# A change to a kernel

A Trainium2 kernel in raw Bass. Each change is traced through the code before it is run; then its result is given, and at the end why.

## The inputs

From the reference program:

~~~python
kernel_name = 'mk_lm_tower_d1_tok_ids256_r4_63e016'
~~~

The reference program's inputs, by name, type and shape:

~~~text
x: int32 [8, 512]
L0_tok_E0: float32 [25000, 75]
L0_tok_E1: float32 [25000, 75]
L0_tok_W0: float32 [75, 64]
L0_tok_b0: float32 [64]
L0_tok_W1: float32 [75, 64]
L0_tok_b1: float32 [64]
L0_tok_Wa: float32 [64, 1]
L0_tok_ba: float32 [1]
L0_attn_Q: float32 [8, 32, 64]
L0_attn_K: float32 [8, 32, 64]
L0_attn_VO: float32 [8, 64, 64]
L0_ffn_W1: float32 [64, 256]
L0_ffn_b1: float32 [256]
L0_ffn_Wg: float32 [256, 8]
L0_ffn_bg: float32 [8]
L0_ffn_Wd: float32 [8, 256, 64]
L0_ffn_bd: float32 [8, 64]
~~~

## The kernel

This version passes the check below. Parts that the changes do not touch are left out, as marked.

~~~python
from contextlib import ExitStack
import numpy as np
import concourse.bass as bass
from concourse import mybir
FP32 = mybir.dt.float32
FP32R = mybir.dt.float32r
INT32 = mybir.dt.int32
ALU = mybir.AluOpType
ACT = mybir.ActivationFunctionType
AX = mybir.AxisListType
B, T, C = 8, 512, 64
EMB = 75
H, R = 8, 32
HID, NE = 256, 8
P = 128
J = T // P
HG = P // R
G = H // HG
M = HID // P
NT = H * J
PAIRS = H // 2
PT = 2 * J
GR = 2 * PAIRS
QUAD = NT // GR
LEAD = 4
S_BANKS, ST_BANKS, SH_BANKS = 3, 2, 2
P_BUFS = 2 * QUAD
VOW = 2 * C + 2
EW = C + 1
EPS = 1e-5
EXP_LN = "natural_log_exp_and_others"
QO, KO, FO, WCOLS = 0, 256, 512, 768
FIRST, LAST = -17, GR * B + 15
BEFORE = (
    ("y1", 16), ("x_t", -8), ("vo30", 9), ("vo31", 9), ("e0_t", -14), ("e1_t", -14), ("vo00", 3), ("vo01", 3),
    ("x2_t", 12), ("row3", 4), ("vo10", 5), ("vo11", 5), ("row0", -2), ("vo20", 7), ("vo21", 7))
BEHIND = (
    ("row1", 0), ("q0", -8), ("k0", -8), ("y2", 17), ("row2", 2), ("y3", 18), ("p0", -13), ("p1", -13),
    ("q1", -4), ("k1", -4), ("hid0", 13), ("hid1", 13), ("gate", 14), ("y0", 15))
OTHERS = {
    "gather": -16, "logits": -12, "alpha": -11, "blend": -11, "moments0": -10, "power0": -10, "normal0": -9, "xa": -9,
    "moments1": 10, "power1": 10, "normal1": 11, "route": 15, "out": 20}
OTHERS.update({f"stack{h}": h - 6 for h in range(H)})
OTHERS.update({f"{name}{p}": 2 * p + at for name, at in (("parts", -2), ("shift", -2), ("ctx", 2), ("acc", 3)) for p in range(PAIRS)})
OTHERS.update({f"mix{j}": 16 + j for j in range(J)})
WHEN = {**dict(BEFORE + BEHIND), **OTHERS}
MOVED = {}
def due(s, name):
    return [b for b in range(B) if GR * b + WHEN[name] + MOVED.get((name, b), 0) == s]
def claims(s, table):
    return [(name, b) for name, _ in table for b in due(s, name)]
CLAIMS = [use for s in range(FIRST, LAST) for table in (BEFORE, BEHIND) for use in claims(s, table)]
PLACE = {use: n for n, use in enumerate(CLAIMS)}
LINKS = {"alpha": 3, "ln1": 4, "ln2": 4, "gate": 7}
def lm_tower(nc, tokens, emb, emb_WB, wa_row, ba_col, weights, vo, vo_last, fb1, Wg, bg_bd, WdT, out):
    ctx = ExitStack()
    with ctx:
        def sb(name, shape, dt=FP32):
            return ctx.enter_context(nc.sbuf_tensor(name, shape, dt))
        def pb(name):
            return ctx.enter_context(nc.psum_tensor(name, [P, 512], FP32))
        def sem(name):
            return ctx.enter_context(nc.semaphore(name))
# ... lines 64 to 83 left out
        rows_t = sb("rows_t", [EMB + 1, 2, T])
        proj_s = sb("proj_s", [P, J, 2, EW])
        lw = sb("lw", [P, J * 2, C])
        logit = sb("logit", [P, J, 2])
        lmax = sb("lmax", [P, J])
        alpha = sb("alpha", [P, J, 2])
        lsum = sb("lsum", [P, J])
        h_all = sb("h_all", [P, B, J, C])
# ... lines 92 to 98 left out
        xa = [sb(f"xa{n}", [P, J, C]) for n in range(2)]
        raw_q = [sb(f"raw_q{g}", [P, 2, T], FP32R) for g in range(G)]
        raw_k = [sb(f"raw_k{g}", [P, 2, T], FP32R) for g in range(G)]
        qst = [sb(f"qst{n}", [3 * R + 2, H, T], FP32R) for n in range(2)]
        kst = [sb(f"kst{n}", [3 * R + 2, H, T], FP32R) for n in range(2)]
# ... lines 104 to 110 left out
        zsum = sb("zsum", [P, J, C])
        h1 = [sb(f"h1{n}", [P, J, C]) for n in range(2)]
# ... lines 113 to 127 left out
        ctx_ps = pb("ctx_ps")
        sh_ps = [pb(f"sh_ps{n}") for n in range(SH_BANKS)]
        def bank(name, b):
            return sh_ps[PLACE[name, b] % SH_BANKS]
        emb_loaded, w_loaded, vo_loaded, late_loaded = sem("emb_loaded"), sem("w_loaded"), sem("vo_loaded"), sem("late_loaded")
        w_split, vox_ready, ident_ready, const_ready = sem("w_split"), sem("vox_ready"), sem("ident_ready"), sem("const_ready")
        ones_ready = sem("ones_ready")
        idx_loaded, idx_rest = sem("idx_loaded"), sem("idx_rest")
        rows_loaded = [sem(f"rows_loaded{j}") for j in range(J)]
        filled = {name: sem(f"filled_{name}") for name, _ in BEFORE + BEHIND}
        emptied = {name: sem(f"emptied_{name}") for name, _ in BEFORE + BEHIND}
        high_ready = {f"{w}{g}": sem(f"high_ready_{w}{g}") for w in "qk" for g in range(G)}
        wa_ready, alpha_in, alpha_exp, alpha_ready = sem("wa_ready"), sem("alpha_in"), sem("alpha_exp"), sem("alpha_ready")
        mixed, h_ready = sem("mixed"), sem("h_ready")
# ... lines 142 to 145 left out
        stacked = [sem(f"stacked{h}") for h in range(H)]
        s_done, max_done = sem("s_done"), sem("max_done")
        high_shift, shift_ready = sem("high_shift"), sem("shift_ready")
        shift_stored = [sem(f"shift_stored{p}") for p in range(PAIRS)]
        st_done, p_done, pv_done, ctx_read = sem("st_done"), sem("p_done"), sem("pv_done"), sem("ctx_read")
        rden_ready, zsum_ready, acc_done = sem("rden_ready"), sem("zsum_ready"), sem("acc_done")
        gate_in, gate_exp, coef_ready = sem("gate_in"), sem("gate_exp"), sem("coef_ready")
        res_ready, out_stored = sem("res_ready"), [sem(f"out_stored{n}") for n in range(2)]
        mix_step, tail_step, tail_mixed = sem("mix_step"), sem("tail_step"), sem("tail_mixed")
        link_sem = {name: sem(f"link_{name}") for name in LINKS}
        STACK = 6 * 16
        block = ctx.enter_context(nc.Block())
        def at_least(eng, sema, value):
            if value > 0:
                eng.wait_ge(sema, value)
        def stack_part(eng, b, h, dst, src, parts):
            g, r = h // HG, (h % HG) * R
            for slot, part in enumerate(parts):
                eng.dma_start(dst[b % 2][slot * R:(slot + 1) * R, h, :].bitcast(FP32),
                              src[g][r:r + R, part, :].bitcast(FP32)).then_inc(stacked[h], 16)
        def stack_queries(eng, b, h):
            eng.wait_ge(emptied[f"q{h // HG}"], b + 1)
            at_least(eng, st_done, NT * (b - 2) + PT * (h // 2 + 1))
            at_least(eng, s_done, NT * (b - 1) + J * (h + 1))
            stack_part(eng, b, h, qst, raw_q, (0, 1, 0))
        def stack_keys(eng, b, h):
            eng.wait_ge(emptied[f"k{h // HG}"], b + 1)
            at_least(eng, st_done, NT * (b - 2) + PT * (h // 2 + 1))
            at_least(eng, s_done, NT * (b - 1) + J * (h + 1))
            stack_part(eng, b, h, kst, raw_k, (0, 0, 1))
        def store_shift(sp, b, p):
            sp.wait_ge(emptied[f"row{p}"], b + 1)
            at_least(sp, st_done, NT * (b - 2) + PT * (p + 1))
            for part in range(2):
                sp.dma_start(qst[b % 2][3 * R + part:3 * R + part + 1, 2 * p:2 * p + 2, :].bitcast(FP32).rearrange("o h (c q) -> o (h c) q", q=P),
                             shift_t[p % 2][part * PT:(part + 1) * PT, :].bitcast(FP32)).then_inc(shift_stored[p], 16)
        def store_out(sp, b):
            if b == B - 1:
                sp.wait_ge(res_ready, J * b + J // 2)
                sp.wait_ge(tail_mixed, J // 2)
            else:
                sp.wait_ge(res_ready, J * (b + 1))
            sp.dma_start(out[b, :, :].rearrange("(p j) c -> p (j c)", j=J), res[b % 2][:, :, :].rearrange("p j c -> p (j c)")).then_inc(out_stored[b % 2], 16)
        @block.sync
        def _(sp):
            sp.dma_start(idx[:, 0, :], tokens[0, :].rearrange("(p j) -> p j", j=J)).then_inc(idx_loaded, 16)
            sp.dma_start(emb_w[:, :, 0:C], emb_WB).then_inc(emb_loaded, 16)
            sp.dma_start(wa[:, :], wa_row.to_broadcast([EMB + 1, C])).then_inc(emb_loaded, 16)
            sp.dma_start(ba[:, :], ba_col).then_inc(emb_loaded, 16)
            for half_ in range(2):
                sp.dma_start(w_raw[half_ * C:(half_ + 1) * C, :], weights).then_inc(w_loaded, 16)
            sp.dma_start(idx[:, 1:B, :], tokens[1:B, :].rearrange("b (p j) -> p b j", j=J)).then_inc(idx_rest, 16)
            sp.dma_start(vo_raw[:, :, :], vo).then_inc(vo_loaded, 16)
            for half_ in range(2):
                sp.dma_start(vo_base[half_ * C:(half_ + 1) * C, :, :].rearrange("d p c -> d (p c)"), vo_last[half_:half_ + 1, :].to_broadcast([C, PAIRS * C])).then_inc(vo_loaded, 16)
            sp.dma_start(fb1_s[:, :], fb1).then_inc(late_loaded, 16)
            sp.dma_start(wg[:, :, :], Wg.rearrange("(m p) e -> p m e", p=P)).then_inc(late_loaded, 16)
            sp.dma_start(bg_bd_s[:, :], bg_bd.to_broadcast([P, NE + NE * C])).then_inc(late_loaded, 16)
            sp.dma_start(wd[:, :, :], WdT.rearrange("(m p) f -> p m f", p=P)).then_inc(late_loaded, 16)
            for s in range(FIRST, LAST):
                for h in range(H):
                    for b in due(s, f"stack{h}"):
                        stack_queries(sp, b, h)
                        if b > 0:
                            stack_keys(sp, b, h)
                for p in range(PAIRS):
                    for b in due(s, f"shift{p}"):
                        store_shift(sp, b, p)
                for b in due(s, "out"):
                    store_out(sp, b)
            for n in range(2):
                sp.wait_ge(out_stored[n], 16 * (B // 2))
        EMB_ALL, W_ALL, VO_ALL, LATE_ALL = 16 * 3, 16 * 2, 16 * 3, 16 * 4
        GP = nc.gpsimd
        def gather(pool, b):
            pool.wait_ge(idx_loaded if b == 0 else idx_rest, 16)
            at_least(pool, filled["e1_t"], b - 1)
            for j in range(J):
                GP.indirect_dma_start(out=rows[b % 2][:, j, :], out_offset=None, in_=emb,
                                      in_offset=bass.IndirectOffsetOnAxis(ap=idx[:, b, j:j + 1], axis=0)
                                      ).then_inc(rows_loaded[j], 16)
        def mix_embeddings(pool, b):
            pool.wait_ge(alpha_ready, b + 1)
            aflat = alpha[:, :, :].rearrange("p j n -> p (j n)").unsqueeze(2).to_broadcast([P, 2 * J, C])
            GP.tensor_tensor(lw[:, :, :], proj_s[:, :, :, 0:C].rearrange("p j n c -> p (j n) c"), aflat, ALU.mult).then_inc(mixed, 1)
            pool.wait_ge(mixed, b + 1)
            w4 = lw[:, :, :].rearrange("p (j n) c -> p j n c", n=2)
            GP.tensor_tensor(h_all[:, b, :, :], w4[:, :, 0, :], w4[:, :, 1, :], ALU.add).then_inc(h_ready, 1)
        def inverse_std(pool, b, n):
            pool.wait_ge(var_ready[n], b + 1)
            GP.tensor_tensor(rstd[n][:, :], var[n][:, :], half[:, :], ALU.pow).then_inc(rstd_ready[n], 1)
        def copy_x(pool, b):
            pool.wait_ge(link_sem["ln1"], LINKS["ln1"] * b + 3)
            at_least(pool, pv_done, NT // 2 * (b - 1))
            GP.tensor_copy(xa[b % 2][:, :, 0:C - 1], sq[0][:, :, 0:C - 1]).then_inc(xa_ready, 1)
        def accumulate_heads(pool, b, p):
            pool.wait_ge(emptied[f"vo{p}0"], b + 1)
            pool.wait_ge(emptied[f"vo{p}1"], b + 1)
            zp = z[p % 2]
            at_least(pool, acc_done, PAIRS * b + p)
            GP.tensor_tensor(zsum[:, :, :], zp[:, :, 0, :], zp[:, :, 1, :], ALU.add).then_inc(zsum_ready, 1)
            pool.wait_ge(zsum_ready, PAIRS * b + p + 1)
            if p == 0:
                at_least(pool, res_ready, J * (b - 1))
                before = h_all[:, b, :, :]
            else:
                before = h1[b % 2][:, :, :]
            GP.tensor_tensor(h1[b % 2][:, :, :], before, zsum[:, :, :], ALU.add).then_inc(acc_done, 1)
        def mix(pool, b, j):
            last = b == B - 1
            if last and j % 2:
                return
            pool.wait_ge(emptied[f"y{j}"], b + 1)
            pool.wait_ge(coef_ready, b + 1)
            before = J * b + (j // 2 if last else j)
            k = 4 * before
            if j == 0:
                at_least(pool, out_stored[b % 2], 16 * (b // 2))
            at_least(pool, res_ready, before)
            cb = coef[b % 2][:, j, :].unsqueeze(2).to_broadcast([P, NE, C])
            GP.tensor_tensor(yc[:, :, :], yb[:, j % 2, :, :], cb, ALU.mult).then_inc(mix_step, 1)
            pool.wait_ge(mix_step, k + 1)
            GP.tensor_tensor(yc[:, 0:4, :], yc[:, 0:4, :], yc[:, 4:8, :], ALU.add).then_inc(mix_step, 1)
            pool.wait_ge(mix_step, k + 2)
            GP.tensor_tensor(yc[:, 0:2, :], yc[:, 0:2, :], yc[:, 2:4, :], ALU.add).then_inc(mix_step, 1)
            pool.wait_ge(mix_step, k + 3)
            GP.tensor_tensor(yc[:, 0, :], yc[:, 0, :], yc[:, 1, :], ALU.add).then_inc(mix_step, 1)
            pool.wait_ge(mix_step, k + 4)
            GP.tensor_tensor(res[b % 2][:, j, :], yc[:, 0, :], h1[b % 2][:, j, :], ALU.add).then_inc(res_ready, 1)
        @block.gpsimd
        def _(pool):
            GP.memset(ident[:, :], 0.0).then_inc(ident_ready, 1)
            pool.wait_ge(ident_ready, 1)
            GP.affine_select(out=ident[:, :], in_=ident[:, :], compare_op=ALU.not_equal, fill=1.0, base=0,
                             pattern=[[-1, P]], channel_multiplier=1).then_inc(ident_ready, 1)
            GP.iota(rank[:, :], pattern=[[-1, NE]], base=NE, channel_multiplier=0,
                    allow_small_or_imprecise_dtypes=True).then_inc(const_ready, 1)
            GP.memset(half[:, :], -0.5).then_inc(const_ready, 1)
            pool.wait_ge(const_ready, 2)
            GP.memset(rows_t[C:EMB + 1, :, :], 1.0).then_inc(const_ready, 1)
            for s in range(FIRST, LAST):
                for j in range(J):
                    for b in due(s, f"mix{j}"):
                        mix(pool, b, j)
                for b in due(s, "power0"):
                    inverse_std(pool, b, 0)
                for b in due(s, "power1"):
                    inverse_std(pool, b, 1)
                for b in due(s, "xa"):
                    copy_x(pool, b)
                for p in range(PAIRS):
                    for b in due(s, f"acc{p}"):
                        accumulate_heads(pool, b, p)
                for b in due(s, "blend"):
                    mix_embeddings(pool, b)
                for b in due(s, "gather"):
                    gather(pool, b)
        AC = nc.scalar
        def exp_probs(act, b, t):
            act.wait_ge(st_done, NT * b + t + 1)
            at_least(act, pv_done, NT // 2 * b + t // 2 - P_BUFS // 2 + 1)
            AC.activation(prob[:, t % P_BUFS, :], st_ps[t % ST_BANKS][:, :], ACT.Exp, scale=-1.0).then_inc(p_done, 1)
        def rows_out(act, b, n):
            act.wait_ge(filled[f"e{n}_t"], b + 1)
            at_least(act, filled[f"p{n}"], b)
            AC.activation(rows_t[0:EMB, n, :], bank(f"e{n}_t", b)[0:EMB, :], ACT.Copy).then_inc(emptied[f"e{n}_t"], 1)
        def proj_out(act, b, n):
            act.wait_ge(filled[f"p{n}"], b + 1)
            at_least(act, mixed, b)
            AC.activation(proj_s[:, :, n, :], bank(f"p{n}", b)[:, 0:J * EW].rearrange("p (j c) -> p j c", c=EW), ACT.Copy).then_inc(emptied[f"p{n}"], 1)
        def alpha_weights(act, b):
            act.wait_ge(alpha_in, b + 1)
            AC.activation(alpha[:, :, :], logit[:, :, :], ACT.Exp).then_inc(alpha_exp, 1)
        def x_out(act, b, n):
            name = ("x_t", "x2_t")[n]
            act.wait_ge(filled[name], b + 1)
            if n == 0:
                at_least(act, filled["k1"], b)
            else:
                at_least(act, filled["hid1"], b)
            AC.activation(xt[n][:, :], bank(name, b)[:, :], ACT.Copy).then_inc(emptied[name], 1)
        def split_high(act, b, g, which):
            name = f"{which}{g}"
            raw, scale = (raw_q, -1.0 / C ** 0.5) if which == "q" else (raw_k, 1.0)
            act.wait_ge(filled[name], b + 1)
            for h in range(g * HG, (g + 1) * HG):
                at_least(act, stacked[h], STACK * b)
            AC.activation(raw[g][:, 0, :], bank(name, b)[:, :], ACT.Copy, scale=scale).then_inc(high_ready[name], 1)
        def row_out(act, b, p):
            act.wait_ge(filled[f"row{p}"], b + 1)
            if p >= 2:
                act.wait_ge(shift_stored[p - 2], 32 * (b + 1))
            else:
                at_least(act, shift_stored[p + 2], 32 * b)
            AC.activation(shift_t[p % 2][:, :], bank(f"row{p}", b)[0:2 * PT, 0:P], ACT.Copy).then_inc(emptied[f"row{p}"], 1)
        def ctx_out(act, b, p):
            act.wait_ge(pv_done, NT // 2 * b + J * (p + 1))
            if p >= 2:
                act.wait_ge(filled[f"vo{p - 2}1"], b + 1)
            else:
                at_least(act, filled[f"vo{p + 2}1"], b)
            AC.activation(ctx_s[p % 2][:, :], ctx_ps[:, :], ACT.Copy).then_inc(ctx_read, 1)
        def gelu(act, b, m):
            act.wait_ge(filled[f"hid{m}"], b + 1)
            at_least(act, filled["y3"], b)
            AC.activation(hid[:, m, :], bank(f"hid{m}", b)[:, :], ACT.Gelu, bias=fb1_s[:, m:m + 1]).then_inc(emptied[f"hid{m}"], 1)
        def gate_weights(act, b):
            act.wait_ge(gate_in, b + 1)
            AC.activation(ge[:, :, :], gd[:, :, :], ACT.Exp).then_inc(gate_exp, 1)
        @block.scalar
        def _(act):
            act.preload_act_table_set(EXP_LN)
            act.wait_ge(const_ready, 3)
            for s in range(FIRST, LAST):
                if 0 <= s < GR * B:
                    for t in range(QUAD):
                        exp_probs(act, s // GR, s % GR * QUAD + t)
                for b in due(s, "x_t"):
                    x_out(act, b, 0)
                for n in range(2):
                    for b in due(s, f"e{n}_t"):
                        rows_out(act, b, n)
                for b in due(s, "x2_t"):
                    x_out(act, b, 1)
                for p in (3, 0):
                    for b in due(s, f"row{p}"):
                        row_out(act, b, p)
                for p in range(PAIRS):
                    for b in due(s, f"ctx{p}"):
                        ctx_out(act, b, p)
                for p in (1, 2):
                    for b in due(s, f"row{p}"):
                        row_out(act, b, p)
                for b in due(s, "logits"):
                    alpha_weights(act, b)
                for g in range(G):
                    for which in "qk":
                        for b in due(s, f"{which}{g}"):
                            split_high(act, b, g, which)
                            if b == 0 and which == "k":
                                for h in range(g * HG, (g + 1) * HG):
                                    stack_keys(act, b, h)
                for n in range(2):
                    for b in due(s, f"p{n}"):
                        proj_out(act, b, n)
                for b in due(s, "hid0"):
                    if b == 0:
                        act.wait_ge(late_loaded, LATE_ALL)
                    for m in range(M):
                        gelu(act, b, m)
                    act.preload_act_table_set(EXP_LN)
                for b in due(s, "gate"):
                    gate_weights(act, b)
        def links(dve, name, b, before=0):
            count = [before]
            def link(ins):
                count[0] += 1
                ins.then_inc(link_sem[name], 1)
                assert count[0] <= LINKS[name]
            def after():
                dve.wait_ge(link_sem[name], LINKS[name] * b + count[0])
            return link, after
        V = nc.vector
        def wide(small, n):
            return small.unsqueeze(2).to_broadcast([P, J, n])
        def row_max(dve, b, n):
            dve.wait_ge(s_done, NT * b + n + 1)
            V.tensor_reduce(neg_max[:, n:n + 1], s_ps[(NT * b + n) % S_BANKS][:, :], AX.X, ALU.min).then_inc(max_done, 1)
        def logit_offsets(dve, b):
            link, after = links(dve, "alpha", b)
            dve.wait_ge(emptied["p0"], b + 1)
            dve.wait_ge(emptied["p1"], b + 1)
            logits = proj_s[:, :, :, C]
            link(V.tensor_reduce(lmax[:, :], logits, AX.X, ALU.max))
            after()
            at_least(dve, alpha_exp, b)
            V.tensor_tensor(logit[:, :, :], logits, wide(lmax[:, :], 2), ALU.subtract).then_inc(alpha_in, 1)
        def alpha_norm(dve, b):
            link, after = links(dve, "alpha", b, 1)
            dve.wait_ge(alpha_exp, b + 1)
            link(V.tensor_reduce(lsum[:, :], alpha[:, :, :], AX.X, ALU.add))
            after()
            link(V.reciprocal(lsum[:, :], lsum[:, :]))
            after()
            V.tensor_tensor(alpha[:, :, :], alpha[:, :, :], wide(lsum[:, :], 2), ALU.mult).then_inc(alpha_ready, 1)
        def source(b, n):
            return h_all[:, b, :, :] if n == 0 else h1[b % 2][:, :, :]
        def moments(dve, b, n):
            link, after = links(dve, f"ln{n + 1}", b)
            if n == 0:
                dve.wait_ge(h_ready, b + 1)
            else:
                dve.wait_ge(acc_done, PAIRS * (b + 1))
            for j in range(J):
                last = V.bn_stats(stats[n][:, j, :], source(b, n)[:, j, :])
            link(last)
            after()
            for j in range(J):
                last = V.bn_aggr(mv[n][:, j, :], stats[n][:, j, :])
            link(last)
            after()
            V.tensor_scalar(var[n][:, :], mv[n][:, :, 1], EPS, None, ALU.add).then_inc(var_ready[n], 1)
# ... lines 448 to 458 left out
        def low_part(dve, b, n):
            links(dve, f"ln{n + 1}", b, 4)[1]()
            V.tensor_tensor(xs[n][:, :, C:2 * C], sq[n][:, :, :], xs[n][:, :, 0:C].bitcast(FP32), ALU.subtract).then_inc(xs_ready[n], 1)
        def split_low(dve, b, g, which):
            name = f"{which}{g}"
            raw, scale = (raw_q, -1.0 / C ** 0.5) if which == "q" else (raw_k, 1.0)
            dve.wait_ge(high_ready[name], b + 1)
            V.scalar_tensor_tensor(raw[g][:, 1, :], bank(name, b)[:, :], scale, raw[g][:, 0, :].bitcast(FP32), ALU.mult, ALU.subtract).then_inc(emptied[name], 1)
        def shift_parts(dve, b, p):
            dve.wait_ge(max_done, NT * b + PT * (p + 1))
            if p >= 2:
                dve.wait_ge(filled[f"row{p - 2}"], b + 1)
            else:
                at_least(dve, filled[f"row{p + 2}"], b)
            nm = neg_max[:, PT * p:PT * (p + 1)]
            V.tensor_copy(shift_s[p % 2][:, 0, :], nm).then_inc(high_shift, 1)
            dve.wait_ge(high_shift, PAIRS * b + p + 1)
            V.tensor_tensor(shift_s[p % 2][:, 1, :], nm, shift_s[p % 2][:, 0, :].bitcast(FP32), ALU.subtract).then_inc(shift_ready, 1)
        def normalise_heads(dve, b, p, u):
            name = f"vo{p}{u}"
            dve.wait_ge(filled[name], b + 1)
            ps = bank(name, b)[:, 0:2 * VOW].rearrange("p (c w) -> p c w", w=VOW)
            own = rden[:, 2 * p + u, :, :]
            V.reciprocal(own, ps[:, :, 2 * C:2 * C + 2]).then_inc(rden_ready, 1)
            dve.wait_ge(rden_ready, 2 * (PAIRS * b + p) + u + 1)
            at_least(dve, acc_done, PAIRS * b + p - 1)
            V.tensor_tensor(z[p % 2][:, 2 * u:2 * u + 2, :, :], ps[:, :, 0:2 * C].rearrange("p c (h e) -> p c h e", e=C),
                            own.unsqueeze(3).to_broadcast([P, 2, 2, C]), ALU.mult).then_inc(emptied[name], 1)
        def gate_logits(dve, b):
            link, after = links(dve, "gate", b)
            dve.wait_ge(filled["gate"], b + 1)
            ps = bank("gate", b)[:, 0:J * NE].rearrange("p (j e) -> p j e", e=NE)
            V.tensor_tensor(gl[:, :, :], ps, bg_bd_s[:, 0:NE].unsqueeze(1).to_broadcast([P, J, NE]), ALU.add).then_inc(emptied["gate"], 1)
            dve.wait_ge(emptied["gate"], b + 1)
            link(V.tensor_reduce(gmax[:, :], gl[:, :, :], AX.X, ALU.max))
            after()
            V.tensor_tensor(gd[:, :, :], gl[:, :, :], wide(gmax[:, :], NE), ALU.subtract).then_inc(gate_in, 1)
# ... lines 496 to 505 left out
        def route(dve, b):
            link, after = links(dve, "gate", b, 5)
            dve.wait_ge(gate_exp, b + 1)
            link(V.tensor_reduce(gsum[:, :], ge[:, :, :], AX.X, ALU.add))
            after()
            link(V.reciprocal(gp[:, :], gsum[:, :]))
            after()
            at_least(dve, res_ready, J * (b - 1))
            V.tensor_tensor(coef[b % 2][:, :, :], geq[:, :, :], wide(gp[:, :], NE), ALU.mult).then_inc(coef_ready, 1)
        def y_out(dve, b, j):
            dve.wait_ge(filled[f"y{j}"], b + 1)
            if b < B - 1 or j < 2:
                at_least(dve, res_ready, J * b + j - 1)
            elif j % 2 == 0:
                dve.wait_ge(res_ready, J * b + j // 2)
            else:
                dve.wait_ge(tail_mixed, j // 2)
            V.tensor_tensor(yb[:, j % 2, :, :].rearrange("p e c -> p (e c)"), bank(f"y{j}", b)[:, :], bg_bd_s[:, NE:], ALU.add).then_inc(emptied[f"y{j}"], 1)
        def tail_mix(dve, j):
            b = B - 1
            y = yb[:, j % 2, :, :]
            steps = 4 * (j // 2)
            dve.wait_ge(emptied[f"y{j}"], B)
            if j == 1:
                dve.wait_ge(coef_ready, B)
                dve.wait_ge(out_stored[b % 2], 16 * (b // 2))
            V.tensor_tensor(y, y, coef[b % 2][:, j, :].unsqueeze(2).to_broadcast([P, NE, C]), ALU.mult).then_inc(tail_step, 1)
            dve.wait_ge(tail_step, steps + 1)
            V.tensor_tensor(yb[:, j % 2, 0:4, :], yb[:, j % 2, 0:4, :], yb[:, j % 2, 4:8, :], ALU.add).then_inc(tail_step, 1)
            dve.wait_ge(tail_step, steps + 2)
            V.tensor_tensor(yb[:, j % 2, 0:2, :], yb[:, j % 2, 0:2, :], yb[:, j % 2, 2:4, :], ALU.add).then_inc(tail_step, 1)
            dve.wait_ge(tail_step, steps + 3)
            V.tensor_tensor(yb[:, j % 2, 0, :], yb[:, j % 2, 0, :], yb[:, j % 2, 1, :], ALU.add).then_inc(tail_step, 1)
            dve.wait_ge(tail_step, steps + 4)
            V.tensor_tensor(res[b % 2][:, j, :], yb[:, j % 2, 0, :], h1[b % 2][:, j, :], ALU.add).then_inc(tail_mixed, 1)
        @block.vector
        def _(dve):
            for n in range(2):
                V.memset(kst[n][3 * R:3 * R + 2, :, :].bitcast(FP32), -1.0).then_inc(ones_ready, 1)
                V.memset(xa[n][:, :, C - 1:C], 1.0).then_inc(ones_ready, 1)
            V.memset(vox[:, :, :], 0.0).then_inc(vox_ready, 1)
            dve.wait_ge(emb_loaded, EMB_ALL)
            V.tensor_tensor(wa_prod[:, :, :], emb_w[:, :, 0:C], wa[:, :].unsqueeze(1).to_broadcast([EMB + 1, 2, C]), ALU.mult).then_inc(wa_ready, 1)
            dve.wait_ge(wa_ready, 1)
            V.tensor_reduce(wa_sum[:, :], wa_prod[:, :, :], AX.X, ALU.add).then_inc(wa_ready, 1)
            dve.wait_ge(wa_ready, 2)
            V.tensor_scalar(emb_w[:, :, C], wa_sum[:, :], ba[:, 0:1], None, ALU.add).then_inc(wa_ready, 1)
            dve.wait_ge(w_loaded, W_ALL)
            V.tensor_copy(w_hi[:, :], w_raw[:, :]).then_inc(w_split, 1)
# ... lines 555 to 559 left out
            for d in range(2):
                rows_ = slice(d * C, (d + 1) * C)
                V.tensor_tensor(vox[rows_, :, d * C:(d + 1) * C], vo_raw[rows_, :, :], vo_base[rows_, :, :], ALU.subtract).then_inc(vox_ready, 1)
                V.tensor_copy(vox[:, :, 2 * C + d:2 * C + d + 1], ident[:, (d + 1) * C - 1:(d + 1) * C].unsqueeze(1).to_broadcast([P, PAIRS, 1])).then_inc(vox_ready, 1)
            for s in range(FIRST, LAST):
                for q in range(QUAD):
# ... lines 566 to 570 left out
                            for b in due(s, f"parts{p}"):
                                shift_parts(dve, b, p)
                for p in range(PAIRS):
                    for u in range(2):
                        for b in due(s, f"vo{p}{u}"):
                            normalise_heads(dve, b, p, u)
                for b in due(s, "y1"):
                    y_out(dve, b, 1)
                    if b == B - 1:
                        tail_mix(dve, 1)
                for b in due(s, "route"):
                    rank_tops(dve, b)
                    route(dve, b)
# ... lines 584 to 589 left out
                    normalise(dve, b, 1)
                    low_part(dve, b, 1)
                for b in due(s, "moments1"):
                    moments(dve, b, 1)
                for b in due(s, "alpha"):
                    alpha_norm(dve, b)
                for b in due(s, "moments0"):
                    moments(dve, b, 0)
                for g in range(G):
                    for which in "qk":
                        for b in due(s, f"{which}{g}"):
                            split_low(dve, b, g, which)
                for b in due(s, "gate"):
                    if b == 0:
                        dve.wait_ge(late_loaded, LATE_ALL)
                        dve.wait_ge(const_ready, 2)
                    gate_logits(dve, b)
                for j in (0, 2, 3):
# ... lines 608 to 611 left out
        PE = nc.tensor
        claimed = []
        def claim(pe, name, b):
            n = PLACE[name, b]
            assert len(claimed) == n
            claimed.append((name, b))
            if n >= SH_BANKS:
                prev, prev_b = CLAIMS[n - SH_BANKS]
                pe.wait_ge(emptied[prev], prev_b + 1)
        def scores(pe, b, n):
            h, c = divmod(n, J)
            k = NT * b + n
            if c == 0:
                pe.wait_ge(stacked[h], STACK * (b + 1))
            at_least(pe, max_done, k - S_BANKS + 1)
            PE.matmul(s_ps[k % S_BANKS][:, :], qst[b % 2][0:3 * R, h, c * P:(c + 1) * P], kst[b % 2][0:3 * R, h, :],
                      start=True, stop=True).then_inc(s_done, 1)
        def scores_t(pe, b, t):
            p, c, d = t // PT, (t % PT) // 2, t % 2
            h = 2 * p + d
            if t % PT == 0:
                pe.wait_ge(shift_stored[p], 32 * (b + 1))
            at_least(pe, p_done, NT * b + t - ST_BANKS + 1)
            PE.matmul(st_ps[t % ST_BANKS][:, :], kst[b % 2][:, h, c * P:(c + 1) * P], qst[b % 2][:, h, :],
                      start=True, stop=True).then_inc(st_done, 1)
        def context(pe, b, m):
            p, c = divmod(m, J)
            if m == 0:
                pe.wait_ge(xa_ready, b + 1)
            if c == 0:
                at_least(pe, ctx_read, PAIRS * b + p)
            pe.wait_ge(p_done, NT * b + 2 * m + 2)
            for d in range(2):
                last = PE.matmul(ctx_ps[d * C:(d + 1) * C, :], xa[b % 2][:, c, :], prob[:, (2 * m + d) % P_BUFS, :],
                                 start=(c == 0), stop=(c == J - 1))
            last.then_inc(pv_done, 1)
        def transposes(pe, name, b, pieces, rows_):
            claim(pe, name, b)
            for j, piece in enumerate(pieces):
                last = PE.transpose(bank(name, b)[0:rows_, j * P:(j + 1) * P], piece, ident[:, :])
            last.then_inc(filled[name], 1)
        def embed_t(pe, b, n):
            name = f"e{n}_t"
            claim(pe, name, b)
            for j in range(J):
                if n == 0:
                    pe.wait_ge(rows_loaded[j], 16 * (b + 1))
                last = PE.transpose(bank(name, b)[0:EMB, j * P:(j + 1) * P], rows[b % 2][:, j, n * EMB:(n + 1) * EMB], ident[:, :])
            last.then_inc(filled[name], 1)
        def embed_proj(pe, b, n):
            name = f"p{n}"
            claim(pe, name, b)
            pe.wait_ge(emptied[f"e{n}_t"], b + 1)
            for j in range(J):
                last = PE.matmul(bank(name, b)[:, j * EW:(j + 1) * EW], rows_t[:, n, j * P:(j + 1) * P], emb_w[:, n, :], start=True, stop=True)
            last.then_inc(filled[name], 1)
        def two_pass(out_ap, o, moving):
            PE.matmul(out_ap, w_hi[:, o:o + P], moving, start=True, stop=False)
            return PE.matmul(out_ap, w_lo[:, o:o + P], moving, start=False, stop=True)
        def project_qk(pe, b, g, which):
            name = f"{which}{g}"
            claim(pe, name, b)
            pe.wait_ge(emptied["x_t"], b + 1)
            two_pass(bank(name, b)[:, :], (QO if which == "q" else KO) + g * P, xt[0][:, :]).then_inc(filled[name], 1)
        def shift_row(pe, b, p):
            pe.wait_ge(shift_ready, PAIRS * b + p + 1)
            transposes(pe, f"row{p}", b, [shift_s[p % 2][:, :, :].bitcast(FP32).rearrange("p a t -> p (a t)")], 2 * PT)
        def project_out(pe, b, p, u):
            name = f"vo{p}{u}"
            claim(pe, name, b)
            pe.wait_ge(ctx_read, PAIRS * b + p + 1)
            for c in range(2):
                q = (2 * u + c) * P
                last = PE.matmul(bank(name, b)[:, c * VOW:(c + 1) * VOW], ctx_s[p % 2][:, q:q + P], vox[:, p, :], start=True, stop=True)
            last.then_inc(filled[name], 1)
        def hidden(pe, b, m):
            name = f"hid{m}"
            claim(pe, name, b)
            pe.wait_ge(emptied["x2_t"], b + 1)
            two_pass(bank(name, b)[:, :], FO + m * P, xt[1][:, :]).then_inc(filled[name], 1)
        def gate(pe, b):
            claim(pe, "gate", b)
            for m in range(M):
                pe.wait_ge(emptied[f"hid{m}"], b + 1)
            for j in range(J):
                for m in range(M):
                    last = PE.matmul(bank("gate", b)[:, j * NE:(j + 1) * NE], hid[:, m, j * P:(j + 1) * P], wg[:, m, :],
                                     start=(m == 0), stop=(m == M - 1))
            last.then_inc(filled["gate"], 1)
        def experts(pe, b, j):
            name = f"y{j}"
            claim(pe, name, b)
            for m in range(M):
                last = PE.matmul(bank(name, b)[:, :], hid[:, m, j * P:(j + 1) * P], wd[:, m, :], start=(m == 0), stop=(m == M - 1))
            last.then_inc(filled[name], 1)
        def next_layer_in(pe, b, n):
            pe.wait_ge(xs_ready[n], b + 1)
            transposes(pe, ("x_t", "x2_t")[n], b, [xs[n][:, j, :].bitcast(FP32) for j in range(J)], P)
        @block.tensor
        def _(pe):
            pe.wait_ge(ident_ready, 2)
            pe.wait_ge(const_ready, 3)
            pe.wait_ge(wa_ready, 3)
            for s in range(FIRST, LAST):
                if s == 0:
                    pe.wait_ge(ones_ready, 4)
                for q in range(QUAD):
                    b, n = divmod(QUAD * (s + LEAD) - 1 + q, NT)
                    if 0 <= b < B:
                        scores(pe, b, n)
                    if q == 0 and 0 <= s < GR * B:
                        for t in range(2):
                            scores_t(pe, s // GR, s % GR * QUAD + t)
                    if q == 1 and 1 <= s <= GR * B:
                        context(pe, (s - 1) // GR, (s - 1) % GR * 2)
                if 0 <= s < GR * B:
                    for t in range(2, QUAD):
                        scores_t(pe, s // GR, s % GR * QUAD + t)
                for b in due(s, "y1"):
                    experts(pe, b, 1)
                for b in due(s, "x_t"):
                    next_layer_in(pe, b, 0)
                for u in range(2):
                    for b in due(s, f"vo3{u}"):
                        project_out(pe, b, 3, u)
                for n in range(2):
                    for b in due(s, f"e{n}_t"):
                        embed_t(pe, b, n)
                for u in range(2):
                    for b in due(s, f"vo0{u}"):
                        if b == 0 and u == 0:
                            pe.wait_ge(vox_ready, 5)
# ... lines 744 to 754 left out
                    for b in due(s, f"vo2{u}"):
                        project_out(pe, b, 2, u)
                if 1 <= s <= GR * B:
                    context(pe, (s - 1) // GR, (s - 1) % GR * 2 + 1)
                for b in due(s, "row1"):
                    shift_row(pe, b, 1)
                for which in "qk":
                    for b in due(s, f"{which}0"):
                        if b == 0:
                            pe.wait_ge(w_split, 2)
                        project_qk(pe, b, 0, which)
                for b in due(s, "y2"):
                    experts(pe, b, 2)
                for b in due(s, "row2"):
                    shift_row(pe, b, 2)
                for b in due(s, "y3"):
                    experts(pe, b, 3)
                for n in range(2):
                    for b in due(s, f"p{n}"):
                        embed_proj(pe, b, n)
                for which in "qk":
                    for b in due(s, f"{which}1"):
                        project_qk(pe, b, 1, which)
                for m in range(M):
                    for b in due(s, f"hid{m}"):
                        hidden(pe, b, m)
# ... lines 781 to 786 left out
def kernel(x, L0_tok_E0, L0_tok_E1, L0_tok_W0, L0_tok_b0, L0_tok_W1, L0_tok_b1, L0_tok_Wa, L0_tok_ba,
# ... lines 788 to 792 left out
    VO = np.asarray(L0_attn_VO).reshape(PAIRS, 2, C, C)
# ... lines 794 to 808 left out
    aps = {n: nc.dram_tensor(n, v.shape, mybir.dt.from_np(v.dtype), kind="ExternalInput").ap() for n, v in arrays.items()}
    out = nc.dram_tensor("out", (B, T, C), FP32, kind="ExternalOutput").ap()
# ... lines 811 to 814 left out
~~~

## The check

Each version is built for the chip and then run in the instruction-level simulator with its race detector on. The run must end, and the outputs must be finite and agree with the reference within bounds. A version can fail by a data race, a semaphore race, a deadlock, NaN or inf, wrong values, a read of memory that it has not written, or a refusal by the build. The simulator fills memory that was never written with NaN and refuses most reads of bytes that still belong to an earlier tile.

## Change 1, to the kernel above

~~~diff
--- before.py
+++ after.py
@@ -29,22 +29,25 @@
 EW = C + 1
 EPS = 1e-5
 EXP_LN = "natural_log_exp_and_others"
+GELU = "gelu_and_others"
 QO, KO, FO, WCOLS = 0, 256, 512, 768
-FIRST, LAST = -17, GR * B + 15
+FIRST, LAST = -19, GR * B + 15
 BEFORE = (
-    ("y1", 16), ("x_t", -8), ("vo30", 9), ("vo31", 9), ("e0_t", -14), ("e1_t", -14), ("vo00", 3), ("vo01", 3),
+    ("x_t", -8), ("vo30", 9), ("vo31", 9), ("y1", 16), ("e0_t", -14), ("e1_t", -14), ("vo00", 3), ("vo01", 3),
     ("x2_t", 12), ("row3", 4), ("vo10", 5), ("vo11", 5), ("row0", -2), ("vo20", 7), ("vo21", 7))
 BEHIND = (
-    ("row1", 0), ("q0", -8), ("k0", -8), ("y2", 17), ("row2", 2), ("y3", 18), ("p0", -13), ("p1", -13),
+    ("row1", 0), ("row2", 2), ("q0", -8), ("k0", -8), ("y2", 17), ("y3", 18), ("p0", -13), ("p1", -13),
     ("q1", -4), ("k1", -4), ("hid0", 13), ("hid1", 13), ("gate", 14), ("y0", 15))
 OTHERS = {
-    "gather": -16, "logits": -12, "alpha": -11, "blend": -11, "moments0": -10, "power0": -10, "normal0": -9, "xa": -9,
+    "gather": -18, "logits": -12, "alpha": -11, "blend": -11, "moments0": -10, "power0": -10, "normal0": -9, "xa": -9,
     "moments1": 10, "power1": 10, "normal1": 11, "route": 15, "out": 20}
 OTHERS.update({f"stack{h}": h - 6 for h in range(H)})
 OTHERS.update({f"{name}{p}": 2 * p + at for name, at in (("parts", -2), ("shift", -2), ("ctx", 2), ("acc", 3)) for p in range(PAIRS)})
 OTHERS.update({f"mix{j}": 16 + j for j in range(J)})
 WHEN = {**dict(BEFORE + BEHIND), **OTHERS}
-MOVED = {}
+MOVED = {(name, 1): 3 for name in ("e0_t", "e1_t", "p0", "p1", "logits")}
+MOVED.update({(name, 1): 2 for name in ("alpha", "blend", "moments0", "power0", "normal0", "xa", "x_t", "q0", "k0")})
+MOVED["y1", B - 2] = 1
 def due(s, name):
     return [b for b in range(B) if GR * b + WHEN[name] + MOVED.get((name, b), 0) == s]
 def claims(s, table):
@@ -131,7 +134,7 @@
             return sh_ps[PLACE[name, b] % SH_BANKS]
         emb_loaded, w_loaded, vo_loaded, late_loaded = sem("emb_loaded"), sem("w_loaded"), sem("vo_loaded"), sem("late_loaded")
         w_split, vox_ready, ident_ready, const_ready = sem("w_split"), sem("vox_ready"), sem("ident_ready"), sem("const_ready")
-        ones_ready = sem("ones_ready")
+        ones_ready, minus_ready = sem("ones_ready"), sem("minus_ready")
         idx_loaded, idx_rest = sem("idx_loaded"), sem("idx_rest")
         rows_loaded = [sem(f"rows_loaded{j}") for j in range(J)]
         filled = {name: sem(f"filled_{name}") for name, _ in BEFORE + BEHIND}
@@ -158,21 +161,27 @@
         def at_least(eng, sema, value):
             if value > 0:
                 eng.wait_ge(sema, value)
-        def stack_part(eng, b, h, dst, src, parts):
-            g, r = h // HG, (h % HG) * R
-            for slot, part in enumerate(parts):
-                eng.dma_start(dst[b % 2][slot * R:(slot + 1) * R, h, :].bitcast(FP32),
-                              src[g][r:r + R, part, :].bitcast(FP32)).then_inc(stacked[h], 16)
-        def stack_queries(eng, b, h):
-            eng.wait_ge(emptied[f"q{h // HG}"], b + 1)
+        def stack_rows(eng, b, h, dst, src, slot, part):
+            r = (h % HG) * R
+            eng.dma_start(dst[b % 2][slot * R:(slot + 1) * R, h, :].bitcast(FP32),
+                          src[h // HG][r:r + R, part, :].bitcast(FP32)).then_inc(stacked[h], 16)
+        def stack_free(eng, b, h):
             at_least(eng, st_done, NT * (b - 2) + PT * (h // 2 + 1))
             at_least(eng, s_done, NT * (b - 1) + J * (h + 1))
-            stack_part(eng, b, h, qst, raw_q, (0, 1, 0))
+        def stack_queries(eng, b, h):
+            stack_free(eng, b, h)
+            eng.wait_ge(high_ready[f"q{h // HG}"], b + 1)
+            stack_rows(eng, b, h, qst, raw_q, 0, 0)
+            stack_rows(eng, b, h, qst, raw_q, 2, 0)
+            eng.wait_ge(emptied[f"q{h // HG}"], b + 1)
+            stack_rows(eng, b, h, qst, raw_q, 1, 1)
         def stack_keys(eng, b, h):
+            stack_free(eng, b, h)
+            eng.wait_ge(high_ready[f"k{h // HG}"], b + 1)
+            stack_rows(eng, b, h, kst, raw_k, 0, 0)
+            stack_rows(eng, b, h, kst, raw_k, 1, 0)
             eng.wait_ge(emptied[f"k{h // HG}"], b + 1)
-            at_least(eng, st_done, NT * (b - 2) + PT * (h // 2 + 1))
-            at_least(eng, s_done, NT * (b - 1) + J * (h + 1))
-            stack_part(eng, b, h, kst, raw_k, (0, 0, 1))
+            stack_rows(eng, b, h, kst, raw_k, 2, 1)
         def store_shift(sp, b, p):
             sp.wait_ge(emptied[f"row{p}"], b + 1)
             at_least(sp, st_done, NT * (b - 2) + PT * (p + 1))
@@ -206,7 +215,7 @@
                 for h in range(H):
                     for b in due(s, f"stack{h}"):
                         stack_queries(sp, b, h)
-                        if b > 0:
+                        if b > 0 or h >= HG:
                             stack_keys(sp, b, h)
                 for p in range(PAIRS):
                     for b in due(s, f"shift{p}"):
@@ -224,13 +233,14 @@
                 GP.indirect_dma_start(out=rows[b % 2][:, j, :], out_offset=None, in_=emb,
                                       in_offset=bass.IndirectOffsetOnAxis(ap=idx[:, b, j:j + 1], axis=0)
                                       ).then_inc(rows_loaded[j], 16)
-        def mix_embeddings(pool, b):
-            pool.wait_ge(alpha_ready, b + 1)
+        def mix_embeddings(eng, b):
+            eng.wait_ge(alpha_ready, b + 1)
+            ops = GP if b > 0 else nc.vector
             aflat = alpha[:, :, :].rearrange("p j n -> p (j n)").unsqueeze(2).to_broadcast([P, 2 * J, C])
-            GP.tensor_tensor(lw[:, :, :], proj_s[:, :, :, 0:C].rearrange("p j n c -> p (j n) c"), aflat, ALU.mult).then_inc(mixed, 1)
-            pool.wait_ge(mixed, b + 1)
+            ops.tensor_tensor(lw[:, :, :], proj_s[:, :, :, 0:C].rearrange("p j n c -> p (j n) c"), aflat, ALU.mult).then_inc(mixed, 1)
+            eng.wait_ge(mixed, b + 1)
             w4 = lw[:, :, :].rearrange("p (j n) c -> p j n c", n=2)
-            GP.tensor_tensor(h_all[:, b, :, :], w4[:, :, 0, :], w4[:, :, 1, :], ALU.add).then_inc(h_ready, 1)
+            ops.tensor_tensor(h_all[:, b, :, :], w4[:, :, 0, :], w4[:, :, 1, :], ALU.add).then_inc(h_ready, 1)
         def inverse_std(pool, b, n):
             pool.wait_ge(var_ready[n], b + 1)
             GP.tensor_tensor(rstd[n][:, :], var[n][:, :], half[:, :], ALU.pow).then_inc(rstd_ready[n], 1)
@@ -238,19 +248,20 @@
             pool.wait_ge(link_sem["ln1"], LINKS["ln1"] * b + 3)
             at_least(pool, pv_done, NT // 2 * (b - 1))
             GP.tensor_copy(xa[b % 2][:, :, 0:C - 1], sq[0][:, :, 0:C - 1]).then_inc(xa_ready, 1)
-        def accumulate_heads(pool, b, p):
-            pool.wait_ge(emptied[f"vo{p}0"], b + 1)
-            pool.wait_ge(emptied[f"vo{p}1"], b + 1)
+        def accumulate_heads(eng, b, p):
+            eng.wait_ge(emptied[f"vo{p}0"], b + 1)
+            eng.wait_ge(emptied[f"vo{p}1"], b + 1)
+            ops = GP if b < B - 1 or p < PAIRS - 1 else nc.vector
             zp = z[p % 2]
-            at_least(pool, acc_done, PAIRS * b + p)
-            GP.tensor_tensor(zsum[:, :, :], zp[:, :, 0, :], zp[:, :, 1, :], ALU.add).then_inc(zsum_ready, 1)
-            pool.wait_ge(zsum_ready, PAIRS * b + p + 1)
+            at_least(eng, acc_done, PAIRS * b + p)
+            ops.tensor_tensor(zsum[:, :, :], zp[:, :, 0, :], zp[:, :, 1, :], ALU.add).then_inc(zsum_ready, 1)
+            eng.wait_ge(zsum_ready, PAIRS * b + p + 1)
             if p == 0:
-                at_least(pool, res_ready, J * (b - 1))
+                at_least(eng, res_ready, J * (b - 1))
                 before = h_all[:, b, :, :]
             else:
                 before = h1[b % 2][:, :, :]
-            GP.tensor_tensor(h1[b % 2][:, :, :], before, zsum[:, :, :], ALU.add).then_inc(acc_done, 1)
+            ops.tensor_tensor(h1[b % 2][:, :, :], before, zsum[:, :, :], ALU.add).then_inc(acc_done, 1)
         def mix(pool, b, j):
             last = b == B - 1
             if last and j % 2:
@@ -284,22 +295,28 @@
             pool.wait_ge(const_ready, 2)
             GP.memset(rows_t[C:EMB + 1, :, :], 1.0).then_inc(const_ready, 1)
             for s in range(FIRST, LAST):
+                for b in due(s, "power1"):
+                    inverse_std(pool, b, 1)
                 for j in range(J):
                     for b in due(s, f"mix{j}"):
                         mix(pool, b, j)
                 for b in due(s, "power0"):
                     inverse_std(pool, b, 0)
-                for b in due(s, "power1"):
-                    inverse_std(pool, b, 1)
                 for b in due(s, "xa"):
                     copy_x(pool, b)
                 for p in range(PAIRS):
                     for b in due(s, f"acc{p}"):
-                        accumulate_heads(pool, b, p)
+                        if b < B - 1 or p < PAIRS - 1:
+                            accumulate_heads(pool, b, p)
                 for b in due(s, "blend"):
-                    mix_embeddings(pool, b)
+                    if b > 0:
+                        mix_embeddings(pool, b)
                 for b in due(s, "gather"):
                     gather(pool, b)
+                    if b == 0:
+                        for n in range(2):
+                            GP.memset(kst[n][3 * R:3 * R + 2, :, :].bitcast(FP32), -1.0).then_inc(minus_ready, 1)
+                            pool.wait_ge(minus_ready, n + 1)
         AC = nc.scalar
         def exp_probs(act, b, t):
             act.wait_ge(st_done, NT * b + t + 1)
@@ -360,11 +377,14 @@
                 if 0 <= s < GR * B:
                     for t in range(QUAD):
                         exp_probs(act, s // GR, s % GR * QUAD + t)
+                if s == GR * B - 1:
+                    act.preload_act_table_set(GELU)
                 for b in due(s, "x_t"):
                     x_out(act, b, 0)
                 for n in range(2):
                     for b in due(s, f"e{n}_t"):
-                        rows_out(act, b, n)
+                        if b > 0 or n == 0:
+                            rows_out(act, b, n)
                 for b in due(s, "x2_t"):
                     x_out(act, b, 1)
                 for p in (3, 0):
@@ -382,8 +402,8 @@
                     for which in "qk":
                         for b in due(s, f"{which}{g}"):
                             split_high(act, b, g, which)
-                            if b == 0 and which == "k":
-                                for h in range(g * HG, (g + 1) * HG):
+                            if b == 0 and g == 0 and which == "k":
+                                for h in range(HG):
                                     stack_keys(act, b, h)
                 for n in range(2):
                     for b in due(s, f"p{n}"):
@@ -541,7 +561,6 @@
         @block.vector
         def _(dve):
             for n in range(2):
-                V.memset(kst[n][3 * R:3 * R + 2, :, :].bitcast(FP32), -1.0).then_inc(ones_ready, 1)
                 V.memset(xa[n][:, :, C - 1:C], 1.0).then_inc(ones_ready, 1)
             V.memset(vox[:, :, :], 0.0).then_inc(vox_ready, 1)
             dve.wait_ge(emb_loaded, EMB_ALL)
@@ -574,6 +593,14 @@
                     for u in range(2):
                         for b in due(s, f"vo{p}{u}"):
                             normalise_heads(dve, b, p, u)
+                for b in due(s, "acc3"):
+                    if b == B - 1:
+                        accumulate_heads(dve, b, PAIRS - 1)
+                for b in due(s, "e1_t"):
+                    if b == 0:
+                        dve.wait_ge(const_ready, 3)
+                        dve.wait_ge(filled["e1_t"], 1)
+                        V.tensor_copy(rows_t[0:EMB, 1, :], bank("e1_t", 0)[0:EMB, :]).then_inc(emptied["e1_t"], 1)
                 for b in due(s, "y1"):
                     y_out(dve, b, 1)
                     if b == B - 1:
@@ -593,6 +620,8 @@
                     moments(dve, b, 1)
                 for b in due(s, "alpha"):
                     alpha_norm(dve, b)
+                    if b == 0:
+                        mix_embeddings(dve, b)
                 for b in due(s, "moments0"):
                     moments(dve, b, 0)
                 for g in range(G):
@@ -710,11 +739,10 @@
         @block.tensor
         def _(pe):
             pe.wait_ge(ident_ready, 2)
-            pe.wait_ge(const_ready, 3)
-            pe.wait_ge(wa_ready, 3)
             for s in range(FIRST, LAST):
                 if s == 0:
-                    pe.wait_ge(ones_ready, 4)
+                    pe.wait_ge(ones_ready, 2)
+                    pe.wait_ge(minus_ready, 2)
                 for q in range(QUAD):
                     b, n = divmod(QUAD * (s + LEAD) - 1 + q, NT)
                     if 0 <= b < B:
@@ -727,13 +755,13 @@
                 if 0 <= s < GR * B:
                     for t in range(2, QUAD):
                         scores_t(pe, s // GR, s % GR * QUAD + t)
-                for b in due(s, "y1"):
-                    experts(pe, b, 1)
                 for b in due(s, "x_t"):
                     next_layer_in(pe, b, 0)
                 for u in range(2):
                     for b in due(s, f"vo3{u}"):
                         project_out(pe, b, 3, u)
+                for b in due(s, "y1"):
+                    experts(pe, b, 1)
                 for n in range(2):
                     for b in due(s, f"e{n}_t"):
                         embed_t(pe, b, n)
@@ -758,6 +786,8 @@
                     context(pe, (s - 1) // GR, (s - 1) % GR * 2 + 1)
                 for b in due(s, "row1"):
                     shift_row(pe, b, 1)
+                for b in due(s, "row2"):
+                    shift_row(pe, b, 2)
                 for which in "qk":
                     for b in due(s, f"{which}0"):
                         if b == 0:
@@ -765,12 +795,13 @@
                         project_qk(pe, b, 0, which)
                 for b in due(s, "y2"):
                     experts(pe, b, 2)
-                for b in due(s, "row2"):
-                    shift_row(pe, b, 2)
                 for b in due(s, "y3"):
                     experts(pe, b, 3)
                 for n in range(2):
                     for b in due(s, f"p{n}"):
+                        if b == 0 and n == 0:
+                            pe.wait_ge(const_ready, 3)
+                            pe.wait_ge(wa_ready, 3)
                         embed_proj(pe, b, n)
                 for which in "qk":
                     for b in due(s, f"{which}1"):
~~~

### Trace

1. The hunks, in order.
   - Tables: `FIRST` becomes -19, `gather` -18, claim order changes, and `MOVED` delays parts of batch 1 by 3 or 2 steps and `y1` of batch 6 by 1.
   - Semaphores: `minus_ready` is new, `ones_ready` counts 2.
   - Stacking: `raw_q`/`raw_k` part 0 is copied on `high_ready`, part 1 on `emptied`. Keys of heads 4-7 of batch 0 move from ACT to SP.
   - Pool: batch 0's blend and the last `accumulate_heads` go to DVE, `power1` goes first, the `kst` memsets arrive.
   - ACT: GELU preload at s=63; `e1_t` of batch 0 is evacuated by DVE.
   - PE: `const_ready`/`wa_ready` waits move to the first `embed_proj`; `y1` and `row2` change places.

2. Does PE still claim in table order? `claim` asserts `len(claimed) == n`. The printed order is x_t, vo3, y1, e0/e1 before, and row1, row2, q0, k0, y2, y3, p, q1, k1, hid behind. Both match the new tuples. `bank` and the wait on the claim three earlier come from the same list, so the moved uses follow automatically.

3. Can split stacking read `raw` part 0 or 1 too early, or let it be overwritten? Part 0 is sent after `high_ready` b+1, which ACT's write of part 0 increments. Part 1 is sent after `emptied` b+1, which DVE's write increments. Six copies per head give 96 = `STACK`. `split_high` of batch b waits `stacked[h]` ≥ 96·b for all four heads, and DVE's part 1 follows `high_ready`. For batch 1, `stack_free` asks `s_done` ≥ 4(h+1), so scores have passed their 96 before more increments begin. Distinct batches do not mix on `stacked`.

4. Do the SP keys of heads 4-7 come in time? `stack4` is at s=-2, and score n=16 is at s=0, q=1 (4·4-1+1=16). The SP items before it need only q1/k1 of batch 0 at s=-4. No cycle is formed.

5. Constants. `kst` rows 96-97 are set on Pool after gather 0, and PE waits `minus_ready` 2 at s=0, before the first `scores_t`; `scores` reads only rows 0-95. `ones_ready` 2 is met by the two `xa` memsets. The removed PE start waits reappear before `p0` of batch 0, the first printed reader of `emb_w` and of the ones row in `rows_t`. Transposes keep `ident_ready` 2.

6. `e1_t` on DVE for batch 0: it waits `const_ready` 3, so the memset over rows 64-75 precedes its write of 0-74. A PSUM-to-SBUF copy in FP32 on VectorE is legal. The increment reaches 1 before PE's `embed_proj(0,1)`, and ACT's batch 1 increment comes after PE's later `embed_t(1,1)`. The two producers are ordered.

7. Batch 0's blend on DVE: `mixed` 1 and `h_ready` 1 come from DVE. Pool's batch 1 write of `lw` needs `alpha_ready` 2, issued by DVE after `moments0` of batch 0 waited `h_ready` 1, so the earlier read of `lw` is done. `proj_s` and `alpha` are guarded by ACT's wait on `mixed` ≥ 1. Batch 1's `logits` and `alpha` both fall at s=-1; the DVE line for logits is left out, so that order cannot be confirmed here.

8. The last `accumulate_heads` (batch 7, p=3, s=65): DVE has just issued the `vo30`/`vo31` normalisation, then waits `acc_done` 31, from Pool's s=63. `zsum` was read before that increment. `moments1` at s=66 waits 32, which DVE itself supplies. `power1` ahead of `mix` at s=66 waits on `moments1`; DVE's y2 before it needs `res_ready` 25, from mix0 at s=64. No cycle there.

9. The delayed `y1` of batch 6: s=65, and `mix1` of batch 6 is also s=65. DVE's y1 there needs `res_ready` ≥ 24, all of batch 5, then y2 needs 25. Both come earlier on Pool. The GELU preload at s=63 follows the last probability exp; `gate` of batch 6 is 62 and batch 7's is 70, after the hid step reloads EXP_LN.

10. Gather against the moved batch 1. `gather` of b is at 8b-18: -18, -10, -2, 6. It increments `rows_loaded[j]` by 16, and PE waits `16 * (b + 1)`. Its only relevant guard is `at_least(pool, filled["e1_t"], b - 1)`, which frees `rows[b % 2]` but says nothing of batch b-1. Is gather b then ordered after PE's wait for batch b-1?
    - b=1: Pool runs `power0` of batch 0 at s=-10 before gather, waiting `var_ready`, which descends from embed_t(0). Ordered.
    - b=3 at s=6: Pool ran blend of batch 2 at s=5 (16-11), waiting `alpha_ready` 3. Ordered; the same holds later (8b-19 before 8b-18).
    - b=2 at s=-2: blend of batch 1 is now at 8-11+2=-1 and `power0` of batch 1 at 0, both after the gather. Pool's items from -10 to -2 are gather 1 and `xa` of batch 0 at -9. The gather's wait is `filled["e1_t"]` ≥ 1, batch 0 only.

11. Consequence: `embed_t(1,0)` at s=-3 waits `rows_loaded[j]` ≥ 32 on PE, while Pool may already have issued gather 2 onto the same four semaphores. Nothing makes gather 1 complete first. The Trainium skill's DMA page says SWDGE posts +1 from each of 16 engines and that two DMAs in flight on one semaphore can satisfy such a wait before the earlier has landed; sharing a queue does not order completion. Before the change, blend of batch 1 at -3 preceded gather 2 at 0 and closed this. The data buffers differ (`rows[1]` read, `rows[0]` written), so the count itself is the hazard; a stale read of `rows[1]` is its possible effect.

12. Weighing. Claim order, stacking, constants and engine moves close on printed waits. The open place is `rows_loaded[j]` ≥ 32, which gather 1 and gather 2 can both feed: an increment not ordered with the wait. In ordinary timing gather 1 would have landed long before, so values may be right and the run may end, but the detector judges ordering. The forecast is a semaphore race; the remaining doubt is whether same-queue DMA increments count as ordered in it.

Verdict before the run: it fails with a semaphore race (chance of passing: 32 in 100).

### Result

The version failed with a semaphore race.

~~~text
SemaphoreRace: PE (I-5057) waits for semaphore $112 rows_loaded0 >= 32, which can be met by Pool (I-1066) (incremented it to 32) and also by Pool (I-1082) (incremented it to 48): on hardware the wait may pass after either.
~~~

## Trying a fix

Steps 10 and 11 found this. The PE wait on rows_loaded0 >= 32 is embed_t(1, 0); Pool I-1066 (to 32) is gather 1 and I-1082 (to 48) is gather 2. `MOVED` put blend 1 behind gather 2, so gather itself must wait for batch b-1's transposes; `filled["e1_t"]` >= b does that.

~~~diff
--- before.py
+++ after.py
@@ -229,5 +229,5 @@
         def gather(pool, b):
             pool.wait_ge(idx_loaded if b == 0 else idx_rest, 16)
-            at_least(pool, filled["e1_t"], b - 1)
+            at_least(pool, filled["e1_t"], b)
             for j in range(J):
                 GP.indirect_dma_start(out=rows[b % 2][:, j, :], out_offset=None, in_=emb,
~~~

Gather b now follows PE's waits on all four `rows_loaded` counts of batch b-1, and the stronger count still frees `rows[b % 2]`. The added risk is a cycle: e1_t of batch 1 is at s=-3 and needs earlier claims emptied, while gather 2 is at s=-2; later gathers have four steps of distance. The larger doubt is a second fault behind the first, such as the left-out DVE order of logits and alpha at s=-1. Chance of passing: 84 in 100.

The patched version passed the check.

The pass confirms that one stronger count orders gather 2 behind batch 1's transposes without a deadlock; the patched version was not run on a chip. It cures the fault and gives up the overlap of gather 2 with batch 1's transposes; by step 10 the other gathers were already ordered behind the batch before. "`MOVED` put blend 1 behind gather 2" is half of it: `gather` also went from -16 to -18. Nor is "gather itself must wait" the sole cure: `rows_loaded` split by `b % 2` could serve too.

## Why change 1 failed

The deciding rule comes from the message and from the Trainium skill's DMA page: two DMAs in flight on one semaphore can satisfy a wait before the earlier has landed.

In the first kernel, Pool ran batch 1's blend at s=-3 and gather 2 at s=0, and the blend's wait on `alpha_ready` 2 descends from `embed_t` of batch 1. After the change gather 2 is at s=-2, ahead of that blend at s=-1, and nothing orders it after PE's wait for 32 or after gather 1's own increments. A chip could then transpose `rows[1]` before gather 1 has filled it. That is harm in principle, though not run.

The trace in hindsight. Steps 10 and 11 decided it: the guard ≥ 1 for gather 2, the blend now at -1, and the shared count of 32.

One statement in step 10 is false: "Pool's items from -10 to -2 are gather 1 and `xa` of batch 0 at -9". `power0` of batch 0 also falls at -10, as the same step says earlier, and gather 2 itself is at -2. The finding stands, since `power0` descends from batch 0 only. Step 4's "need only q1/k1 of batch 0 at s=-4" is also false: `stack0` to `stack3`, which SP runs before `stack4`, need `q0` of batch 0, at s=-8. That is earlier still, so its conclusion that no cycle is formed stands. Step 2's "the wait on the claim three earlier" is false too: `SH_BANKS` is 2, so `claim` waits on the claim two earlier. Its conclusion stands, since `bank` uses the same count. Step 5's "the first printed reader of `emb_w`" holds for PE alone: DVE reads `emb_w` before that, for `wa_prod`, after its own wait on `emb_loaded`.

The result settles the doubt in step 12: being issued on one queue did not order these DMA increments for the detector. Step 7 left the DVE order of `logits` and `alpha` open, because a line is left out. The patched version passed, so the simulator met no other fault there.

To carry over. When a change of schedule moves a consumer later or a DMA earlier, check for each shared counting semaphore that the next batch's DMA is still held until the earlier batch's wait has passed, or until the increments which that wait counts have all arrived. Either order is enough. An order that came only from another instruction on the same queue can vanish.
